# A change to a kernel

A Trainium2 kernel in Tile for eight cores. Each change is traced through the code before it is run; then its result is given, and at the end why.

## The inputs

From the reference program:

~~~python
kernel_name = 'mk_macaron_d1_jaxref_r8_2fffa6'
~~~

The reference program's inputs, by name, type and shape, before any split over the cores:

~~~text
L0_attn_hidden_states: bfloat16 [8, 256, 512]
L0_attn_Wq: bfloat16 [4096, 512]
L0_attn_Wk: bfloat16 [1024, 512]
L0_attn_Wv: bfloat16 [1024, 512]
L0_attn_Wo: bfloat16 [512, 4096]
L0_ffn_router_w: bfloat16 [512, 16]
L0_ffn_router_b: bfloat16 [16]
L0_ffn_router_bias: bfloat16 [16]
L0_ffn_ew1: bfloat16 [16, 512, 128]
L0_ffn_eb1: bfloat16 [16, 128]
L0_ffn_ew2: bfloat16 [16, 512, 128]
L0_ffn_eb2: bfloat16 [16, 128]
L0_ffn_ew3: bfloat16 [16, 128, 512]
L0_ffn_eb3: bfloat16 [16, 512]
L0_ffn_sw1: bfloat16 [512, 256]
L0_ffn_sb1: bfloat16 [256]
L0_ffn_sw2: bfloat16 [512, 256]
L0_ffn_sb2: bfloat16 [256]
L0_ffn_sw3: bfloat16 [256, 512]
L0_ffn_sb3: bfloat16 [512]
~~~

## The kernel

This version passes the check below.

~~~python
import numpy as np
import ml_dtypes
import concourse.tile as tile
import concourse.bass as bass
from concourse import mybir
from concourse.kernels.custom_comms.operand import get_peer_info
from concourse.libnrt import PhysicalAddress, logical_to_physical_core_id
BF = mybir.dt.bfloat16
F32 = mybir.dt.float32
U32 = mybir.dt.uint32
I32 = mybir.dt.int32
ACTF = mybir.ActivationFunctionType
ALU = mybir.AluOpType
AX = mybir.AxisListType
ET = mybir.EngineType
S, E, H, KV, D = 256, 512, 32, 8, 128
NE, INTER, SI = 16, 128, 256
WARM0, WARM1, WARM2, WARM3 = 40, 4, 26, 5
NS = 5
SCALE = 1.0 / float(np.sqrt(D))
NEG = -1e30
WHY = "an index that max_index found in a row of 16"
WHYN = "a count of 16 flags"
def input_shard_spec():
    return {"L0_attn_hidden_states": (("core_a", "core_b", "hbm"), None, None)}
def kernel(tc, ins, outs):
    nc = tc.nc
    out = outs[0]
    x_in = ins["L0_attn_hidden_states"]
    def I(k):
        h = ins["L0_ffn_" + k]
        return h[tuple(slice(None) for _ in h.shape)]
    Wq, Wk, Wv, Wo = (ins["L0_attn_W" + c] for c in "qkvo")
    inv = 1.0 / (10000.0 ** (np.arange(0, D, 2, dtype=np.float32) / D))
    ang = np.arange(S, dtype=np.float32)[None, :] * inv[:, None]
    ang = np.concatenate([ang, ang], 0)
    sgn = np.concatenate([np.ones((64, 1)), -np.ones((64, 1))], 0)
    tabs = np.stack([np.cos(ang), np.sin(ang) * sgn], 1).astype(ml_dtypes.bfloat16)
    tabs_d = nc.inline_tensor(tabs, name="rope_tabs")
    ii = np.arange(128)
    mA = np.where(ii[None, :] >= ii[:, None], 0.0, NEG)
    mB = np.where(ii[None, :] <= ii[:, None], 0.0, NEG)
    eye = np.eye(128)
    io = np.concatenate([np.tile(np.arange(16)[None], (128, 1)), np.arange(128)[:, None], np.full((128, 1), -0.5)], 1)
    cst = np.concatenate([eye, np.ones((128, 16)), 2 * eye, io, 0.5 * eye, 4 * eye], 1).astype(ml_dtypes.bfloat16)
    cst_d = nc.inline_tensor(cst, name="cst_tab")
    msk = np.concatenate([np.tile(mA, 4), np.tile(mB, 4)], 1).astype(ml_dtypes.bfloat16)
    msk_d = nc.inline_tensor(msk, name="msk_tab")
    with (
        tc.sbuf_pool(name="w", bufs=1) as W,
        tc.sbuf_pool(name="a", bufs=1) as A,
        tc.sbuf_pool(name="t", bufs=2) as T,
        tc.psum_pool(name="ps", bufs=4) as PS,
        tc.psum_pool(name="tp", bufs=2) as PT,
        tc.psum_pool(name="acc", bufs=2) as PA,
    ):
        zero = W.tile([128, 128], BF, name="zero")
        nc.vector.memset(zero[:], 0.0)
        tiny = W.tile([128, 1], F32, name="tiny")
        nc.scalar.activation(tiny[:], zero[:, 0:1], ACTF.Exp)
        x = [A.tile([128, E], BF, name=f"x{t}") for t in range(2)]
        for t in range(2):
            nc.sync.dma_start(x[t][:], x_in[0, t * 128:(t + 1) * 128, :])
        cs = W.tile([128, 546], BF, name="cs")
        nc.sync.dma_start(cs[:], cst_d[:])
        ident, ones, ident2, identh, ident4 = cs[:, 0:128], cs[:, 128:144], cs[:, 144:272], cs[:, 290:418], cs[:, 418:546]
        rw = W.tile([128, 4, NE], BF, name="rw")
        nc.sync.dma_start(rw[:], I("router_w").rearrange("(p c) e -> p c e", c=4))
        rbb = W.tile([128, 2, NE], BF, name="rbb")
        nc.sync.dma_start(rbb[:, 0, :], I("router_b")[None, :].broadcast_to([128, NE]))
        nc.sync.dma_start(rbb[:, 1, :], I("router_bias")[None, :].broadcast_to([128, NE]))
        iot = W.tile([128, 18], F32, name="iot")
        nc.gpsimd.tensor_copy(iot[:], cs[:, 272:290])
        iota, iotap = iot[:, 0:16], iot[0:16, 16:17]
        mhalf_t = W.tile([128, 1], F32, name="mhalf")
        nc.vector.memset(mhalf_t[:], -0.5)
        mhalf = mhalf_t[:]
        sb = W.tile([2, 2, 128], BF, name="sb")
        nc.gpsimd.dma_start(sb[:, 0, :], I("sb1").rearrange("(a b) -> a b", b=128))
        nc.gpsimd.dma_start(sb[:, 1, :], I("sb2").rearrange("(a b) -> a b", b=128))
        sw1 = W.tile([128, 4, SI], BF, name="sw1")
        sw2 = W.tile([128, 4, SI], BF, name="sw2")
        sw3 = W.tile([128, 2, E], BF, name="sw3")
        nc.sync.dma_start(sw1[:], I("sw1").rearrange("(p c) i -> p c i", c=4))
        nc.sync.dma_start(sw2[:], I("sw2").rearrange("(p c) i -> p c i", c=4))
        nc.sync.dma_start(sw3[:], I("sw3").rearrange("(k p) e -> p k e", p=128))
        eb = W.tile([16, 2, 128], BF, name="eb")
        nc.sync.dma_start(eb[:, 0, :], I("eb1"))
        nc.sync.dma_start(eb[:, 1, :], I("eb2"))
        b3 = W.tile([17, E], BF, name="b3")
        nc.sync.dma_start(b3[0:16, :], I("eb3"))
        nc.sync.dma_start(b3[16:17, :], I("sb3")[None, :])
        b3x2 = W.tile([17, E], BF, name="b3x2")
        msk_t = W.tile([128, 1024], BF, name="msk")
        mask = [msk_t[:, 0:512], msk_t[:, 512:1024]]
        tabs_t = W.tile([128, 2, S], BF, name="tabs")
        big = W.tile([128, 3, NE, E], BF, name="big")
        bigf = big[:].rearrange("p a b c -> p (a b c)")
        WvT = bigf[:, 0:4096].rearrange("p (c n) -> p c n", c=4)
        WkT = bigf[:, 4096:8192].rearrange("p (c n) -> p c n", c=4)
        WqT = [bigf[:, 8192 + 2048 * g:8192 + 2048 * (g + 1)].rearrange("p (c n) -> p c n", c=4) for g in range(KV)]
        WoT = W.tile([128, KV, 4, E], BF, name="WoT")
        nc.sync.dma_start_transpose(WvT, Wv[:, :])
        def load_attn_weights():
            nc.sync.dma_start_transpose(WkT, Wk[:, :])
            for g in range(KV + 4):
                if g < KV:
                    nc.sync.dma_start_transpose(WqT[g], Wq[g * 512:(g + 1) * 512, :])
                if g == 0:
                    nc.sync.dma_start(tabs_t[:], tabs_d[:])
                    nc.sync.dma_start(msk_t[:], msk_d[:])
                if g >= 4:
                    nc.sync.dma_start_transpose(WoT[:, g - 4], Wo[:, (g - 4) * 512:(g - 3) * 512])
        def psum(shape, dt, name):
            return PS.tile(shape, dt, name=name, tag="ps")
        def warm(n):
            wp = psum([128, 128], F32, "warm")
            for _ in range(n):
                nc.tensor.matmul(wp[:], lhsT=zero[:], rhs=zero[:], start=True, stop=True)
        warm(WARM0)
        sbT = W.tile([128, 4], F32, name="sbT")
        sbh = W.tile([128, 2], F32, name="sbh")
        def shared_bias():
            sb_ps = psum([128, 4], F32, "sb_ps")
            for j in range(2):
                nc.tensor.matmul(sb_ps[:, 2 * j:2 * j + 2], lhsT=sb[:, j, :], rhs=ident[0:2, 0:2], start=True, stop=True)
            nc.vector.tensor_copy(sbT[:], sb_ps[:])
            nc.vector.tensor_scalar(sbh[:], sb_ps[:, 0:2], 0.5, None, ALU.mult)
        def layernorm_steps(src, strided, dst, eps=1e-5, copy=None, on_act=False):
            st = T.tile([128, 6], F32, name="st")
            nc.vector.bn_stats(st[:], src)
            if copy is not None:
                nc.scalar.copy(copy, src)
                src = copy
            if on_act:
                yield
            mv = T.tile([128, 2], F32, name="mv")
            nc.vector.bn_aggr(mv[:], st[:])
            ve = T.tile([128, 1], F32, name="ve")
            nc.vector.tensor_scalar(ve[:], mv[:, 1:2], eps, None, ALU.add)
            yield
            rstd = T.tile([128, 1], F32, name="rstd")
            nc.gpsimd.tensor_tensor(rstd[:], ve[:], mhalf, ALU.pow)
            yield
            xn = T.tile([128, E], BF, name="xn")
            nc.vector.tensor_scalar(xn[:], src, mv[:, 0:1], rstd[:], ALU.subtract, ALU.mult)
            yield
            tp = PT.tile([128, 4, 128], BF, name="tpx", tag="tp")
            for c in range(4):
                src_c = xn[:].rearrange("p (q c) -> p c q", c=4)[:, c, :] if strided else xn[:, c * 128:(c + 1) * 128]
                nc.tensor.transpose(tp[:, c, :], src_c, ident)
            yield
            (nc.scalar.copy if on_act else nc.vector.tensor_copy)(dst, tp[:])
            yield
        class FFN:
            def __init__(self, srcs, tag, resident, copies=None, steps=False):
                self.steps = self.route(srcs, tag, resident, copies or [None] * len(srcs))
                self.hs = [[] for _ in srcs]
                self.acc = [None] * len(srcs)
                if not steps:
                    for _ in self.steps:
                        pass
            def route(self, srcs, tag, resident, copies):
                self.nt, self.tag, self.resident = nt, _, _ = len(srcs), tag, resident
                self.n = n = 128 * nt
                self.xT = A.tile([128, 4, n], BF, name="xT_" + tag)
                self.gT = A.tile([17, n], BF, name="gT_" + tag)
                lns = [layernorm_steps(srcs[t], True, self.xT[:, :, t * 128:(t + 1) * 128], copy=copies[t]) for t in range(nt)]
                for _ in range(5):
                    for ln in lns:
                        next(ln)
                    yield
                lg = psum([128, nt, NE], F32, "lg")
                for t in range(nt):
                    for c in range(4):
                        nc.tensor.matmul(lg[:, t, :], lhsT=self.xT[:, c, t * 128:(t + 1) * 128], rhs=rw[:, c, :],
                                         start=(c == 0), stop=(c == 3))
                yield "logits"
                l = T.tile([128, nt, NE], F32, name="l" + str(nt))
                nc.vector.tensor_tensor(l[:], lg[:], rbb[:, 0:1, :].broadcast_to([128, nt, NE]), ALU.add)
                nm = T.tile([128, nt], F32, name="nm" + str(nt))
                nc.vector.tensor_reduce(nm[:], l[:], axis=AX.X, op=ALU.max, negate=True)
                yield "maxed"
                ex = T.tile([128, nt, NE], F32, name="ex" + str(nt))
                sm = T.tile([128, nt], F32, name="sm" + str(nt))
                for t in range(nt):
                    nc.scalar.activation(ex[:, t, :], l[:, t, :], ACTF.Exp, bias=nm[:, t:t + 1], accum_out=sm[:, t:t + 1])
                yield
                rs = T.tile([128, nt], F32, name="rs" + str(nt))
                nc.vector.reciprocal(rs[:], sm[:])
                sc = T.tile([128, nt, NE], F32, name="sc" + str(nt))
                m8 = T.tile([128, nt, 8], F32, name="m8" + str(nt))
                i8 = T.tile([128, nt, 8], U32, name="i8" + str(nt))
                for t in range(nt):
                    nc.vector.scalar_tensor_tensor(sc[:, t, :], ex[:, t, :], rs[:, t:t + 1], rbb[:, 1, :], ALU.mult, ALU.add)
                for t in range(nt):
                    nc.vector.max(m8[:, t, :], sc[:, t, :])
                for t in range(nt):
                    nc.vector.max_index(i8[:, t, :], m8[:, t, :], sc[:, t, :])
                oh = T.tile([128, nt, 2, NE], BF, name="oh" + str(nt))
                nc.vector.tensor_tensor(oh[:], iota[:, None, None, :].broadcast_to([128, nt, 2, NE]),
                                        i8[:, :, 0:2, None].broadcast_to([128, nt, 2, NE]), ALU.is_equal)
                nz = T.tile([128, nt, NE], BF, name="nz" + str(nt))
                nc.vector.tensor_tensor(nz[:], oh[:, :, 0, :], oh[:, :, 1, :], ALU.add)
                yield
                cn = psum([16, NE], F32, "cn")
                for t in range(nt):
                    nc.tensor.matmul(cn[:], lhsT=ones, rhs=nz[:, t, :], start=(t == 0), stop=(t == nt - 1))
                gab = T.tile([128, nt, 2, NE], F32, name="gab" + str(nt))
                nc.vector.tensor_tensor(gab[:], oh[:], m8[:, :, 0:2, None].broadcast_to([128, nt, 2, NE]), ALU.mult)
                gate = T.tile([128, nt, 17], BF, name="gate" + str(nt))
                nc.gpsimd.memset(gate[:, :, 16:17], 1.0)
                nc.vector.tensor_tensor(gate[:, :, 0:16], gab[:, :, 0, :], gab[:, :, 1, :], ALU.add)
                yield "counted"
                key = T.tile([16, NE], F32, name="key")
                nc.vector.scalar_tensor_tensor(key[:], cn[:], 32.0, iota[0:16, :], ALU.mult, ALU.add)
                self.ixlo = A.tile([16, 8], U32, name="ixlo_" + tag)
                self.idx = idx = A.tile([16, 16], U32, name="idx_" + tag)
                k8 = T.tile([16, 8], F32, name="k8")
                nc.vector.max(k8[:], key[:])
                nc.vector.max_index(self.ixlo[:], k8[:], key[:])
                self.regs = {}
                key2 = T.tile([16, NE], F32, name="key2")
                nc.vector.match_replace(key2[:], k8[:], key[:], -1.0)
                self.nf = T.tile([16, NE], F32, name="nf")
                nact = T.tile([16, 1], F32, name="nact")
                nc.vector.tensor_scalar(self.nf[:], key[:], 31.5, 0.0, ALU.is_gt, ALU.add, accum_out=nact[:])
                k8b = T.tile([16, 8], F32, name="k8b")
                nc.vector.max(k8b[:], key2[:])
                self.ni = A.tile([16, 1], I32, name="ni_" + tag)
                nc.vector.tensor_copy(self.ni[:], nact[:])
                nc.vector.max_index(idx[:, 8:16], k8b[:], key2[:])
                nc.vector.tensor_copy(idx[:, 0:8], self.ixlo[:])
                self.P = A.tile([16, 16], BF, name="P_" + tag)
                nc.vector.tensor_scalar(self.P[:], idx[:], iotap, None, ALU.is_equal)
                yield "ranked"
                gps = PT.tile([17, n], BF, name="gps", tag="tp")
                for t in range(nt):
                    nc.tensor.transpose(gps[:, t * 128:(t + 1) * 128], gate[:, t, :], ident)
                self.G = A.tile([128, NE, n], BF, name="G_" + tag, tag={"f1": "qT", "f20": "G", "f21": "kT"}[tag])
                yield
                bps = psum([128, 2, 16], F32, "bps")
                for j in range(2):
                    nc.tensor.matmul(bps[:, j, :], lhsT=eb[:, j, :], rhs=self.P[:], start=True, stop=True)
                nc.vector.tensor_copy(self.gT[:], gps[:])
                yield
                self.bT = A.tile([128, 2, 16], F32, name="bT_" + tag)
                nc.vector.tensor_copy(self.bT[:], bps[:])
                self.bh = A.tile([128, 16], F32, name="bh_" + tag)
                nc.vector.tensor_scalar(self.bh[:], bps[:, 0, :], 0.5, None, ALU.mult)
                self.w = {}
            def load_regs(self, s0, n):
                _, vals = nc.values_load_multi_w_load_instructions(
                    (self.ixlo if s0 + n <= 8 else self.idx)[0:1, s0:s0 + n], engines=[ET.PE] if self.resident else [ET.SP], min_val=0,
                    max_val=NE - 1, skip_runtime_bounds_check_because=WHY)
                for j, v in enumerate(vals):
                    self.regs[s0 + j] = v
                    if self.resident:
                        self.w[s0 + j] = [big[:, k, bass.ds(v, 1), :].rearrange("p o i -> p (o i)") for k in range(3)]
            def load(self, s, e=None):
                e = self.regs[s] if e is None else e
                w = W.tile([128, 3, E], BF, name=f"slot{s}_{self.tag}", tag=f"sl{s}")
                for j, nm in enumerate(("ew1", "ew2")):
                    nc.sync.dma_start(w[:, j, :].rearrange("p (c i) -> p c i", c=4),
                                  I(nm)[bass.ds(e, 1)].rearrange("o (p c) i -> p (o c) i", c=4))
                self.last_load = nc.sync.dma_start(w[:, 2, :], I("ew3")[bass.ds(e, 1)].rearrange("o p e -> p (o e)"))
                self.w[s] = [w[:, k, :] for k in range(3)]
            def gates(self, s0, ns):
                n = self.n
                per = 512 // n
                for s in range(s0, s0 + ns, per):
                    per = min(per, s0 + ns - s)
                    gp = psum([128, per, n], F32, "gp")
                    for j in range(per):
                        nc.tensor.matmul(gp[:, j, :], lhsT=self.P[:, s + j:s + j + 1].broadcast_to([16, 128]),
                                         rhs=self.gT[0:16, :], start=True, stop=True)
                    nc.scalar.copy(self.G[:, s:s + per, :], gp[:])
            def hidden(self, ts, w1, w2, bh, b1, b2, w3, g, spread=False):
                lo, n = ts[0] * 128, 128 * len(ts)
                hp = psum([128, 2, n], F32, "hp")
                for j, w in enumerate((w1, w2)):
                    for c in range(4):
                        nc.tensor.matmul(hp[:, j, :], lhsT=w(c), rhs=self.xT[:, c, lo:lo + n],
                                         start=(c == 0), stop=(c == 3))
                if not self.resident:
                    s1 = T.tile([128, n], BF, name="s1", bufs=2)
                    nc.scalar.activation(s1[:], hp[:, 0, :], ACTF.Silu, bias=b1)
                    return ts, hp, s1, None, b2, w3, g
                za = T.tile([128, n], F32, name="za", bufs=3)
                nc.scalar.activation(za[:], hp[:, 0, :], ACTF.Identity, bias=b1)
                if g is not None:
                    gz = T.tile([128, n], F32, name="gz", bufs=3)
                    nc.gpsimd.tensor_tensor(gz[:], za[:], g, ALU.mult)
                    za = gz
                th = T.tile([128, n], F32, name="th", bufs=3)
                nc.scalar.activation(th[:], hp[:, 0, :], ACTF.Tanh, bias=bh, scale=0.5)
                if spread:
                    hb = T.tile([128, n], F32, name="hb", bufs=2)
                    nc.scalar.activation(hb[:], hp[:, 1, :], ACTF.Identity, bias=b2)
                    u = T.tile([128, n], F32, name="zz", bufs=2)
                    nc.gpsimd.tensor_tensor(u[:], za[:], hb[:], ALU.mult)
                    return ts, None, u, th, b2, w3, None
                return ts, hp, za, th, b2, w3, None
            def hidden_fin(self, unit):
                ts, hp, ag, th, b2, w3, g = unit
                n = 128 * len(ts)
                if th is not None and hp is None:
                    u = ag
                elif th is not None:
                    u = T.tile([128, n], F32, name="zz", bufs=2)
                    nc.vector.scalar_tensor_tensor(u[:], hp[:, 1, :], b2, ag[:], ALU.add, ALU.mult)
                hh = T.tile([128, n], BF, name="hh", tag="hh" if g is not None else "hhs", bufs=4)
                if th is not None:
                    nc.vector.scalar_tensor_tensor(hh[:], th[:], 1.0, u[:], ALU.add, ALU.mult)
                else:
                    nc.vector.scalar_tensor_tensor(hh[:], hp[:, 1, :], b2, ag[:], ALU.add, ALU.mult)
                if g is not None:
                    hg = T.tile([128, n], BF, name="hg", bufs=5)
                    nc.vector.tensor_tensor(hg[:], hh[:], g, ALU.mult)
                    hh = hg
                for j, t in enumerate(ts):
                    self.hs[t].append((hh[:, j * 128:(j + 1) * 128], w3))
            def down(self, t, stop=False):
                for k, (hh, w3) in enumerate(self.hs[t]):
                    nc.tensor.matmul(self.acc[t][:], lhsT=hh, rhs=w3, start=False,
                                     stop=stop and k == len(self.hs[t]) - 1)
                self.hs[t] = []
            def shared(self, ts, k):
                for t in ts:
                    if self.acc[t] is None:
                        self.acc[t] = PA.tile([128, E], F32, name="facc", tag="acc")
                return self.hidden(ts, lambda c: sw1[:, c, k * 128:(k + 1) * 128], lambda c: sw2[:, c, k * 128:(k + 1) * 128],
                                   sbh[:, k:k + 1], sbT[:, k:k + 1], sbT[:, 2 + k:3 + k], sw3[:, k, :], None)
            def slot(self, ts, s, spread=False):
                w = self.w[s]
                return self.hidden(ts, lambda c: w[0][:, c * 128:(c + 1) * 128], lambda c: w[1][:, c * 128:(c + 1) * 128],
                                   self.bh[:, s:s + 1], self.bT[:, 0, s:s + 1], self.bT[:, 1, s:s + 1], w[2],
                                   self.G[:, s, ts[0] * 128:(ts[-1] + 1) * 128], spread)
            def any_slot(self, i):
                Ps = T.tile([16, 1], BF, name="Ps")
                nc.vector.tensor_copy(Ps[:], self.P[:, bass.ds(i, 1)])
                bs = T.tile([128, 3], F32, name="bs")
                for j in range(2):
                    nc.vector.tensor_copy(bs[:, j:j + 1], self.bT[:, j, bass.ds(i, 1)])
                nc.vector.tensor_copy(bs[:, 2:3], self.bh[:, bass.ds(i, 1)])
                ix = T.tile([1, 1], U32, name="ix")
                nc.vector.tensor_copy(ix[:], self.idx[0:1, bass.ds(i, 1)])
                e = nc.values_load(ix[0:1, 0:1], engines=[ET.PE] if self.resident else [ET.SP], min_val=0,
                                   max_val=NE - 1, skip_runtime_bounds_check_because=WHY)
                if self.resident:
                    w = [big[:, k, bass.ds(e, 1), :].rearrange("p o i -> p (o i)") for k in range(3)]
                else:
                    self.load("x", e)
                    w = self.w["x"]
                n = self.n
                gp = psum([128, n], F32, "gp")
                nc.tensor.matmul(gp[:], lhsT=Ps[:].broadcast_to([16, 128]), rhs=self.gT[0:16, :], start=True, stop=True)
                g = T.tile([128, n], BF, name="g1")
                nc.scalar.copy(g[:], gp[:])
                ts = list(range(self.nt))
                self.hidden_fin(self.hidden(
                    ts, lambda c: w[0][:, c * 128:(c + 1) * 128], lambda c: w[1][:, c * 128:(c + 1) * 128],
                    bs[:, 2:3], bs[:, 0:1], bs[:, 1:2], w[2], g[:]))
                for t in ts:
                    self.down(t)
            def bias3(self, t, stop=False):
                nc.tensor.matmul(self.acc[t][:], lhsT=self.gT[:, t * 128:(t + 1) * 128], rhs=(b3x2 if self.resident else b3)[:],
                                 start=False, stop=stop)
        x2 = [A.tile([128, E], BF, name=f"x2_{t}") for t in range(2)]
        def rest(fs, ni):
            n_act = nc.values_load(ni[0:1, 0:1], min_val=0, max_val=NE, skip_runtime_bounds_check_because=WHYN)
            with tc.If(n_act > NS):
                for f in fs:
                    held, f.hs = f.hs, [[] for _ in f.hs]
                    if f.resident:
                        f.load_regs(NS, 2)
                    f.gates(NS, 2)
                    for s in range(NS, NS + 2):
                        f.hidden_fin(f.slot(list(range(f.nt)), s))
                        for t in range(f.nt):
                            f.down(t)
                    f.hs = held
                with tc.If(n_act > NS + 2):
                    with tc.For_i(NS + 2, n_act, 1) as i:
                        for f in fs:
                            held, f.hs = f.hs, [[] for _ in f.hs]
                            f.any_slot(i)
                            f.hs = held
        f1 = FFN([x[0][:], x[1][:]], "f1", False, steps=True)
        def f1_route():
            for k, mark in enumerate(f1.steps):
                if k == 2:
                    shared_bias()
                if mark == "logits":
                    sh0 = f1.shared([0, 1], 0)
                    warm(14)
                if mark == "counted":
                    sh1 = f1.shared([0, 1], 1)
                    warm(4)
                if mark == "ranked":
                    f1.hidden_fin(sh0)
            f1.hidden_fin(sh1)
            for t in range(2):
                nc.tensor.matmul(f1.acc[t][:], lhsT=ident2, rhs=x[t][:], start=True, stop=False)
        with tc.manual_schedule(engines={ET.PE, ET.DVE}):
            f1_route()
        f1.load_regs(0, NS + 2)
        for s in range(NS + 2):
            f1.load(s)
        with tc.issue_after(f1.last_load.ins):
            load_attn_weights()
        rest([f1], f1.ni)
        xaT = A.tile([128, 4, S], BF, name="xaT")
        with tc.manual_schedule(engines={ET.PE, ET.DVE}):
            f1.gates(0, NS)
            for t in range(2):
                f1.down(t)
                f1.bias3(t)
            units = []
            for s in range(NS):
                if s < 1:
                    warm(WARM1)
                units.append(f1.slot([0, 1], s))
                if s > 0:
                    for t in range(2):
                        f1.down(t)
                    f1.hidden_fin(units[s - 1])
            for t in range(2):
                f1.down(t)
            f1.hidden_fin(units[-1])
            warm(8)
            for t in range(2):
                f1.down(t, stop=True)
            ln0, ln1 = (layernorm_steps(f1.acc[t][:], False, xaT[:, :, t * 128:(t + 1) * 128], 4e-5, x2[t][:], True)
                        for t in range(2))
            next(ln0)
            next(ln0)
            next(ln0)
            next(ln1)
            next(ln0)
            next(ln1)
            next(ln1)
            warm(WARM2)
            next(ln0)
            next(ln0)
            next(ln1)
            next(ln1)
            next(ln1)
        v = A.tile([128, 2, KV * D], BF, name="v")
        def v_proj(t, n):
            pv = psum([128, 512], F32, "pv")
            for c in range(4):
                nc.tensor.matmul(pv[:], lhsT=xaT[:, c, t * 128:(t + 1) * 128], rhs=WvT[:, c, n * 512:(n + 1) * 512],
                                 start=(c == 0), stop=(c == 3))
            nc.scalar.copy(v[:, t, n * 512:(n + 1) * 512], pv[:])
            yield
        cosb = tabs_t[:, 0:1, :].broadcast_to([128, 2, S])
        sinb = tabs_t[:, 1:2, :].broadcast_to([128, 2, S])
        def proj_rope(w, dst, scale, split=1, add_eng=nc.gpsimd):
            pq = psum([128, 2, S], F32, "pq")
            n = S if split == 1 else 128
            for t in range(split):
                for j in range(2):
                    for c in range(4):
                        nc.tensor.matmul(pq[:, j, t * n:(t + 1) * n], lhsT=w[:, c, j * 128:(j + 1) * 128],
                                         rhs=xaT[:, c, t * n:(t + 1) * n], start=(c == 0), stop=(c == 3))
            raw = T.tile([128, 2, S], BF, name="raw", bufs=5)
            nc.scalar.activation(raw[:], pq[:], ACTF.Copy, scale=scale)
            yield
            qc = T.tile([128, 2, S], BF, name="qc", bufs=3)
            nc.vector.tensor_tensor(qc[:], raw[:], cosb, ALU.mult)
            qs = T.tile([128, 2, S], BF, name="qs", bufs=3)
            nc.vector.tensor_tensor(qs[0:64], raw[64:128], sinb[64:128], ALU.mult)
            nc.vector.tensor_tensor(qs[64:128], raw[0:64], sinb[0:64], ALU.mult)
            add_eng.tensor_tensor(dst, qc[:], qs[:], ALU.add)
        kT = A.tile([128, KV, S], BF, name="kT")
        qT = A.tile([128, H, S], BF, name="qT")
        oacc = {}
        x3 = [A.tile([128, E], BF, name=f"x3_{t}") for t in range(2)]
        def k_proj(j, **kw):
            return proj_rope(WkT[:, :, j * 256:(j + 1) * 256], kT[:, 2 * j:2 * j + 2, :], 1.0, 2, **kw)
        def q_proj(g, j, **kw):
            return proj_rope(WqT[g][:, :, j * 256:(j + 1) * 256], qT[:, g * 4 + 2 * j:g * 4 + 2 * j + 2, :], SCALE, **kw)
        def all_of(*gens):
            for gen in gens:
                for _ in gen:
                    pass
        seq = [(g, 0) for g in range(KV)] + [(g, 1) for g in range(KV)]
        N = len(seq)
        sps, nms, prs, pns, pts, ats = {}, {}, {}, {}, {}, {}
        v_at = {0: (1, 0), 1: (1, 1), 3: (0, 0), 4: (0, 1)}
        def scores(i):
            g, b = seq[i]
            qs_, ks_ = b * 128, (1 - b) * 128
            sps[i] = sp = psum([128, 4, 128], F32, "sp")
            nc.tensor.matmul(sp[:].rearrange("p h q -> p (h q)"), lhsT=ident, rhs=mask[b], start=True, stop=True)
            for h in range(4):
                nc.tensor.matmul(sp[:, h, :], lhsT=qT[:, g * 4 + h, qs_:qs_ + 128], rhs=kT[:, g, ks_:ks_ + 128],
                                 start=False, stop=True, skip_group_check=True)
        def rowmax(i):
            nms[i] = nmx = T.tile([128, 4], F32, name="nmx", bufs=4)
            nc.vector.tensor_reduce(nmx[:], sps[i][:], axis=AX.X, op=ALU.max, negate=True)
        def expo(i):
            sp = sps.pop(i)
            nmx = nms.pop(i)
            p = T.tile([128, 4, 128], BF, name="p", bufs=3)
            sums = T.tile([128, 4], F32, name="sums", bufs=4)
            for h in range(4):
                nc.scalar.activation(p[:, h, :], sp[:, h, :], ACTF.Exp, bias=nmx[:, h:h + 1],
                                     accum_out=sums[:, h:h + 1])
            prs[i] = p, sums
        def norm(i):
            p, sums = prs.pop(i)
            rec = T.tile([128, 4], F32, name="rec", bufs=4)
            nc.vector.reciprocal(rec[:], sums[:])
            pns[i] = pn = T.tile([128, 4, 128], BF, name="pn", bufs=3)
            for h in (3, 0, 1, 2):
                (nc.gpsimd if seq[i][1] == 1 and h == 3 else nc.vector).tensor_scalar(pn[:, h, :], p[:, h, :], rec[:, h:h + 1], None, ALU.mult)
        def transp(i):
            pn = pns.pop(i)
            pT_ps = PT.tile([128, 4, 128], BF, name="pT_ps", tag="tp")
            for h in (0, 1, 2, 3):
                nc.tensor.transpose(pT_ps[:, h, :], pn[:, h, :], ident)
            pts[i] = pT = T.tile([128, 512], BF, name="pT", bufs=3)
            nc.scalar.copy(pT[:], pT_ps[:].rearrange("p h q -> p (h q)"))
        def av(i):
            g, b = seq[i]
            ps = PT.tile([128, 4, 128], F32, name="av", tag="tp")
            nc.tensor.matmul(ps[:].rearrange("p h q -> p (h q)"), lhsT=v[:, 1 - b, g * 128:(g + 1) * 128], rhs=pts.pop(i)[:],
                             start=True, stop=True)
            ats[i] = aT = T.tile([128, 4, 128], BF, name="aT", bufs=4)
            if b == 0:
                nc.scalar.copy(aT[:], ps[:])
            else:
                nc.vector.tensor_copy(aT[:], ps[:])
        def wo(i):
            g, b = seq[i]
            aT = ats.pop(i)
            if g == 0:
                oacc[b] = PA.tile([128, E], F32, name="oacc", tag="acc")
                nc.tensor.matmul(oacc[b][:], lhsT=identh, rhs=x2[b][:], start=True, stop=False)
            for h in range(4):
                nc.tensor.matmul(oacc[b][:], lhsT=aT[:, h, :], rhs=WoT[:, g, h, :],
                                 start=False, stop=(g == KV - 1 and h == 3))
        def experts(k):
            nm = ("ew1", "ew2", "ew3")[k]
            for e0 in range(0, NE, 4):
                if k < 2:
                    nc.sync.dma_start(big[:, k, e0:e0 + 4, :].rearrange("p e (c i) -> p e c i", c=4),
                                      I(nm)[e0:e0 + 4].rearrange("e (p c) i -> p e c i", c=4))
                else:
                    nc.sync.dma_start(big[:, k, e0:e0 + 4, :], I(nm)[e0:e0 + 4].rearrange("e p n -> p e n"))
        all_of(k_proj(0, add_eng=nc.vector), q_proj(0, 0, add_eng=nc.vector), q_proj(0, 1), k_proj(1), q_proj(1, 0), q_proj(1, 1),
               k_proj(2), q_proj(2, 0), q_proj(2, 1), k_proj(3))
        f2 = []
        old = []
        units = []
        route_at = {(KV + 4, 1), (KV + 4, 2), (KV + 5, 0), (KV + 5, 1), (KV + 5, 2), (KV + 6, 0), (KV + 6, 1),
                    (KV + 6, 2), (KV + 7, 1), (KV + 8, 0), (KV + 8, 1), (KV + 9, 0), (KV + 9, 1), (KV + 9, 2)}
        def route_step(i, j):
            if (i, j) == (KV + 4, 1):
                f2.append(FFN([oacc[0][:]], "f20", True, [x3[0][:]], steps=True))
            if (i, j) in route_at:
                next(f2[0].steps, None)
        def unit(k):
            units.append(f2[0].shared([0], k) if k < 2 else f2[0].slot([0], k - 2, True))
        def fin(k):
            f2[0].hidden_fin(units[k])
        def ffn_jobs(i):
            f20 = f2[0]
            if i == N + 2:
                wo(N - 2)
                all_of(f20.steps)
                f20.load_regs(0, NS)
                f20.gates(0, NS)
                unit(0)
                wo(N - 1)
        with tc.manual_schedule(engines={ET.PE, ET.Activation, ET.DVE, ET.Pool}):
            for i in range(N + 3):
                gens = []
                if i in v_at:
                    gens.append(v_proj(*v_at[i]))
                if i + 3 < KV:
                    gens += [q_proj(i + 3, 0), q_proj(i + 3, 1)]
                if i < N:
                    scores(i)
                    rowmax(i)
                    expo(i)
                if 0 <= i - 1 < N:
                    norm(i - 1)
                all_of(*old)
                for gen in gens[:1]:
                    next(gen)
                route_step(i, 0)
                if 0 <= i - 5 < N:
                    wo(i - 5)
                if 0 <= i - 2 < N:
                    transp(i - 2)
                route_step(i, 1)
                for gen in gens[1:]:
                    next(gen)
                old = gens
                if 0 <= i - 3 < N:
                    av(i - 3)
                route_step(i, 2)
                if i == KV:
                    nc.vector.tensor_scalar(b3x2[:], b3[:], 2.0, None, ALU.mult)
                if i > N:
                    ffn_jobs(i)
                if i in (2, 5, 7):
                    experts({2: 1, 5: 0, 7: 2}[i])
            f20, f21 = f2[0], FFN([oacc[1][:]], "f21", True, [x3[1][:]], steps=True)
            f2.append(f21)
            def chain():
                next(f21.steps, None)
            chain()
            chain()
            nc.tensor.matmul(f20.acc[0][:], lhsT=ident4, rhs=x3[0][:], start=True, stop=False)
            unit(1)
            fin(0)
            unit(2)
            chain()
            chain()
            fin(1)
            unit(3)
            chain()
            f20.down(0)
            chain()
            fin(2)
            unit(4)
            chain()
            chain()
            fin(3)
            f20.down(0)
            unit(5)
            chain()
            v0 = f21.shared([0], 0)
            nc.tensor.matmul(f21.acc[0][:], lhsT=ident4, rhs=x3[1][:], start=True, stop=False)
            chain()
            unit(6)
            fin(4)
            f20.down(0)
            chain()
            chain()
            v1 = f21.shared([0], 1)
            fin(5)
            f21.hidden_fin(v0)
            chain()
            chain()
            f20.down(0)
            f21.down(0)
            fin(6)
            f21.gates(0, NS)
            warm(WARM3)
            f21.hidden_fin(v1)
            f21.bias3(0)
            f20.down(0)
            f21.down(0)
            warm(WARM3)
            all_of(f21.steps)
            f21.load_regs(0, NS)
        mine = [A.tile([128, E], BF, name=f"mine{t}") for t in range(2)]
        every = [WoT[:, 2 * t:2 * t + 2].rearrange("p g h e -> p (g h) e") for t in range(2)]
        nimax = A.tile([16, 1], I32, name="nimax")
        nc.vector.tensor_tensor(nimax[:], f2[0].ni[:], f2[1].ni[:], ALU.max)
        rest(f2, nimax)
        with tc.collective(replica_groups=[list(range(8))], shared_outs=every, sems=4) as cc:
            def routes(arm):
                rank = arm.logical % 8
                pas = [PhysicalAddress.from_phys(logical_to_physical_core_id(arm.logical - rank + r, arm.node_id_4),
                                                 node_id=arm.node_id_4) for r in range(8)]
                return rank, [get_peer_info(pa, pas[0]) for pa in pas]
            def send(t):
                for arm in tc.SwitchCoreId([ET.Pool]):
                    rank, peers = routes(arm)
                    if rank:
                        to = peers[rank]
                        cc.remote_dma(every[t][:, rank], mine[t][:], remote_sem=cc.sems[2 * t + rank // 4], pid=to.peer_pid,
                                      routing_id=to.peer_routing_id, dma_engine_mask=to.peer_dma_mask)
                    elif t == 0:
                        cc.wait_entry_barrier(synchronizes=[every[0]])
            def store():
                for arm in tc.SwitchCoreId([ET.Pool, ET.SP]):
                    rank, peers = routes(arm)
                    if rank == 0:
                        for t in range(2):
                            nc.sync.dma_start(out[0, t * 128:(t + 1) * 128, :], mine[t][:])
                            for k, (a, b) in enumerate(((1, 4), (4, 8))):
                                cc.wait_inc(cc.sems[2 * t + k], sum(bin(p.peer_dma_mask).count("1") for p in peers[a:b]),
                                            acquire=[every[t][:, a:b]])
                                nc.sync.dma_start(out[a:b, t * 128:(t + 1) * 128, :].rearrange("r p e -> p r e"),
                                                  every[t][:, a:b])
            with tc.manual_schedule(engines={ET.PE, ET.Activation, ET.DVE}):
                units = []
                for s in range(NS):
                    units.append(f21.slot([0], s))
                    if s == 0:
                        f20.bias3(0, True)
                        nc.scalar.activation(mine[0][:], f20.acc[0][:], ACTF.Copy, scale=0.25)
                        send(0)
                    f21.down(0)
                    if s > 0:
                        f21.hidden_fin(units[s - 1])
                f21.hidden_fin(units[-1])
                f21.down(0, stop=True)
                nc.scalar.activation(mine[1][:], f21.acc[0][:], ACTF.Copy, scale=0.25)
            send(1)
            store()
~~~

## The check

Each version is built for the chip and then run in the instruction-level simulator with its race detector on. The run must end, and the outputs must be finite and agree with the reference within bounds. A version can fail by a data race, a semaphore race, a deadlock, NaN or inf, wrong values, a read of memory that it has not written, or a refusal by the build. The simulator fills memory that was never written with NaN and refuses most reads of bytes that still belong to an earlier tile. Tile gives a tile its slot at its first write; tiles of one tag take their slots in the order in which the code first writes them, while other ready work may be reordered; a deadlock over slots is found when the kernel is built.

## Change 1, to the kernel above

~~~diff
--- before.py
+++ after.py
@@ -16,6 +16,7 @@
 S, E, H, KV, D = 256, 512, 32, 8, 128
 NE, INTER, SI = 16, 128, 256
 WARM0, WARM1, WARM2, WARM3 = 40, 4, 26, 5
+DM = 6
 NS = 5
 SCALE = 1.0 / float(np.sqrt(D))
 NEG = -1e30
@@ -493,20 +494,26 @@
             g, b = seq[i]
             qs_, ks_ = b * 128, (1 - b) * 128
             sps[i] = sp = psum([128, 4, 128], F32, "sp")
-            nc.tensor.matmul(sp[:].rearrange("p h q -> p (h q)"), lhsT=ident, rhs=mask[b], start=True, stop=True)
+            if i < DM:
+                nc.tensor.matmul(sp[:].rearrange("p h q -> p (h q)"), lhsT=ident, rhs=mask[b], start=True, stop=True)
             for h in range(4):
                 nc.tensor.matmul(sp[:, h, :], lhsT=qT[:, g * 4 + h, qs_:qs_ + 128], rhs=kT[:, g, ks_:ks_ + 128],
-                                 start=False, stop=True, skip_group_check=True)
+                                 start=i >= DM, stop=True, skip_group_check=True)
         def rowmax(i):
             nms[i] = nmx = T.tile([128, 4], F32, name="nmx", bufs=4)
-            nc.vector.tensor_reduce(nmx[:], sps[i][:], axis=AX.X, op=ALU.max, negate=True)
+            if i < DM:
+                nc.vector.tensor_reduce(nmx[:], sps[i][:], axis=AX.X, op=ALU.max, negate=True)
+            else:
+                for h in range(4):
+                    nc.vector.tensor_tensor_reduce(sps[i][:, h, :], sps[i][:, h, :], mask[seq[i][1]][:, 0:128], -1.0, 3e38,
+                                                   ALU.add, ALU.min, nmx[:, h:h + 1])
         def expo(i):
             sp = sps.pop(i)
             nmx = nms.pop(i)
             p = T.tile([128, 4, 128], BF, name="p", bufs=3)
             sums = T.tile([128, 4], F32, name="sums", bufs=4)
             for h in range(4):
-                nc.scalar.activation(p[:, h, :], sp[:, h, :], ACTF.Exp, bias=nmx[:, h:h + 1],
+                nc.scalar.activation(p[:, h, :], sp[:, h, :], ACTF.Exp, bias=nmx[:, h:h + 1], scale=1.0 if i < DM else -1.0,
                                      accum_out=sums[:, h:h + 1])
             prs[i] = p, sums
         def norm(i):
@@ -514,8 +521,8 @@
             rec = T.tile([128, 4], F32, name="rec", bufs=4)
             nc.vector.reciprocal(rec[:], sums[:])
             pns[i] = pn = T.tile([128, 4, 128], BF, name="pn", bufs=3)
-            for h in (3, 0, 1, 2):
-                (nc.gpsimd if seq[i][1] == 1 and h == 3 else nc.vector).tensor_scalar(pn[:, h, :], p[:, h, :], rec[:, h:h + 1], None, ALU.mult)
+            for h in (2, 3, 0, 1):
+                (nc.gpsimd if i >= KV and h >= 2 else nc.vector).tensor_scalar(pn[:, h, :], p[:, h, :], rec[:, h:h + 1], None, ALU.mult)
         def transp(i):
             pn = pns.pop(i)
             pT_ps = PT.tile([128, 4, 128], BF, name="pT_ps", tag="tp")
@@ -529,7 +536,7 @@
             nc.tensor.matmul(ps[:].rearrange("p h q -> p (h q)"), lhsT=v[:, 1 - b, g * 128:(g + 1) * 128], rhs=pts.pop(i)[:],
                              start=True, stop=True)
             ats[i] = aT = T.tile([128, 4, 128], BF, name="aT", bufs=4)
-            if b == 0:
+            if i < 3:
                 nc.scalar.copy(aT[:], ps[:])
             else:
                 nc.vector.tensor_copy(aT[:], ps[:])
@@ -555,10 +562,10 @@
         f2 = []
         old = []
         units = []
-        route_at = {(KV + 4, 1), (KV + 4, 2), (KV + 5, 0), (KV + 5, 1), (KV + 5, 2), (KV + 6, 0), (KV + 6, 1),
-                    (KV + 6, 2), (KV + 7, 1), (KV + 8, 0), (KV + 8, 1), (KV + 9, 0), (KV + 9, 1), (KV + 9, 2)}
+        route_at = {(KV + 5, 1), (KV + 5, 2), (KV + 6, 0), (KV + 6, 2), (KV + 7, 0), (KV + 7, 1), (KV + 7, 2),
+                    (KV + 8, 0), (KV + 8, 1), (KV + 9, 1), (KV + 9, 2), (KV + 10, 0), (KV + 10, 1)}
         def route_step(i, j):
-            if (i, j) == (KV + 4, 1):
+            if (i, j) == (KV + 5, 1):
                 f2.append(FFN([oacc[0][:]], "f20", True, [x3[0][:]], steps=True))
             if (i, j) in route_at:
                 next(f2[0].steps, None)
@@ -637,27 +644,18 @@
             v0 = f21.shared([0], 0)
             nc.tensor.matmul(f21.acc[0][:], lhsT=ident4, rhs=x3[1][:], start=True, stop=False)
             chain()
-            unit(6)
             fin(4)
             f20.down(0)
-            chain()
-            chain()
-            v1 = f21.shared([0], 1)
+            warm(WARM3)
+            chain()
+            chain()
             fin(5)
             f21.hidden_fin(v0)
             chain()
             chain()
-            f20.down(0)
-            f21.down(0)
-            fin(6)
-            f21.gates(0, NS)
-            warm(WARM3)
-            f21.hidden_fin(v1)
-            f21.bias3(0)
             f20.down(0)
             f21.down(0)
             warm(WARM3)
-            all_of(f21.steps)
             f21.load_regs(0, NS)
         mine = [A.tile([128, E], BF, name=f"mine{t}") for t in range(2)]
         every = [WoT[:, 2 * t:2 * t + 2].rearrange("p g h e -> p (g h) e") for t in range(2)]
@@ -691,17 +689,22 @@
                                 nc.sync.dma_start(out[a:b, t * 128:(t + 1) * 128, :].rearrange("r p e -> p r e"),
                                                   every[t][:, a:b])
             with tc.manual_schedule(engines={ET.PE, ET.Activation, ET.DVE}):
-                units = []
+                f21.bias3(0)
+                unit(6)
+                units2 = [f21.shared([0], 1)]
+                f21.gates(0, NS)
+                fin(6)
                 for s in range(NS):
-                    units.append(f21.slot([0], s))
+                    units2.append(f21.slot([0], s))
                     if s == 0:
+                        f20.down(0)
                         f20.bias3(0, True)
                         nc.scalar.activation(mine[0][:], f20.acc[0][:], ACTF.Copy, scale=0.25)
                         send(0)
                     f21.down(0)
-                    if s > 0:
-                        f21.hidden_fin(units[s - 1])
-                f21.hidden_fin(units[-1])
+                    f21.hidden_fin(units2[s])
+                f21.down(0)
+                f21.hidden_fin(units2[-1])
                 f21.down(0, stop=True)
                 nc.scalar.activation(mine[1][:], f21.acc[0][:], ACTF.Copy, scale=0.25)
             send(1)
~~~

### Trace

1. Hunks in diff order.
- `DM = 6`: a new constant.
- `scores`: the mask matmul runs only for `i < DM`; the four head matmuls take `start=i >= DM`. Touches tag `ps`.
- `rowmax`: for `i >= DM`, four `tensor_tensor_reduce` calls write `sps[i]` in place and fill `nmx`.
- `expo`: activation scale is -1.0 for `i >= DM`.
- `norm`: heads 2 and 3 go to GpSimd for `i >= KV`.
- `av`: copies move to VectorE from i = 3.
- `route_at`: 13 entries, and f20 is built at (13,1).
- Tail: unit(6), `v1`, `f21.gates`, `f21.bias3` and `all_of(f21.steps)` leave the first manual block; one warm moves to an earlier place in it.
- Collective block: the moved pieces are rebuilt with `units2`.

2. Do four `start=True` matmuls in one bank destroy each other? `sp` is [128,4,128] F32, 2048 bytes, one bank. For i = 6, head 0 writes columns 0–127 and sets their bits; head 1 clears all the bits of the bank and overwrites columns 128–255. The Trainium skill's PSUM page says that `first_mm` clears bits and not data. Each column is written once and nothing accumulates later, so no sum is lost. For i = 5 the mask matmul starts and the heads accumulate, as before.

3. Is the reduce legal, and is its arithmetic right? `tensor_tensor_reduce(sps[i][:, h, :], sps[i][:, h, :], mask[...][:, 0:128], -1.0, 3e38, ALU.add, ALU.min, nmx[:, h:h+1])` has one PSUM input and one SBUF input; the PSUM page's limit is one PSUM tensor input. The output is fp32 in PSUM, a 4-byte dtype. Both operands start at partition 0. Reading the operands as out, in0, in1, scale, initial value, op0, op1, accumulator, the tile becomes -(s+m), and `nmx` becomes min(3e38, -(s+m)) = -max. The builder's signature is not printed, so this reading rests on the operands' order and their consistent use.

Then exp(-1·(-(s+m)) + nmx) = exp(s+m-max). Masked entries hold +1e30, scale to -1e30 and give 0. `mA` and `mB` are each tiled four times, so columns 0:128 serve every head. `msk_t` is loaded early. For i = 6 and 7 b is 0, from 8 on b is 1, and `seq[i][1]` follows that.

4. Can ScalarE read the bank while VectorE still writes it? All four reduces stand before `expo(i)` in the code, and Tile serializes two engines on one bank within a tensor. The `nmx` columns add a true dependency as well.

5. `norm`: GpSimd reads `p` and `rec` and writes `pn`, all SBUF. `transp` reads `pn` by head, so it depends on both writers. The VectorE copy in `av` reads PSUM fp32 and writes bf16 SBUF, which is legal.

6. Is f20 built after oacc[0] is complete? `wo(7)` runs at outer i = 12 with stop; f20's first step is at (13,1). `oacc[1]` is first written at i = 13 by `wo(8)` in the second `acc` slot. `f20.acc` is first written by the `ident4` matmul after the loop, when oacc[0]'s readers are already in the code.

7. Are 13 steps enough? `route` gives 5 LayerNorm yields, then logits, maxed, ex, nz, counted, ranked, G, gT: 13 yields, and a 14th `next` runs to the end. The 14th comes from `all_of(f20.steps)` in `ffn_jobs(18)`, before `load_regs`. Closed.

8. Tag `tp` has two slots; can the new steps block it? Step 4 (`tpx` transposes) is at (14,2), after av(11); step 5 (its copy) is at (15,0), before transp(13). No `tp` tile lies between. `gps` is written at (18,0) and copied at (18,1); transp(16) does not exist, and av(15) comes after. `lg` is written at (15,1), read at (15,2); `cn` at (17,1), read at (17,2). Tag `ps` has four slots. No cycle.

9. Does f21 finish without `all_of(f21.steps)`? Counting `chain()`: 2, 4, 5, 6, 8, 9, 10, then 12 after the new warm, 14 after `f21.hidden_fin(v0)`. The 14th sets `bT`, `bh` and `self.w = {}`; `load_regs(0, NS)` follows and fills `w`. Complete.

10. `rest(f2, nimax)` now runs before `f21.gates(0, NS)`. f21.G (tag `kT`) therefore gets its first write inside `tc.If(n_act > NS)`, by `f.gates(NS, 2)`. If the branch is skipped, is the old `kT` still being read when G is written outside? The outer write is `nc.scalar.copy(self.G..., gp[:])`, which needs its gp matmul; PE matmuls complete in program order, and all score matmuls precede it. Those in turn waited for kT's writers. Every byte read by `slot(s)` for s = 0..4 is written by that gates call (s = 0–3, then 4). f1.G has the same first write inside the branch, though no earlier tile in its tag, so the builder's handling here is only partly shown.

11. Pending lists across `rest`: fin(5) is followed by `f20.down(0)` and v0 by `f21.down(0)`, so both are empty. f20.w[4] now lives across the branch: one more PE value beside f21's five. How many registers remain is not shown.

12. Collective block. `units` holds indices 0..5, is no longer rebound, and unit(6) appends index 6, slot 4 of f20. `fin(6)` finds it. units2 = [shared 1]. s = 0: slot 0 appended, f20.down takes slot 4, `bias3(0, True)` stops, mine[0] is copied, shared 1 is finished. s = 1: shared 1 goes down, slot 0 is finished. s = 4: slot 4 appended, slot 3 finished. After: down slot 3, finish slot 4, down with stop. Both accumulators get two shared halves, five slots, the bias and the residual.

13. Slots there: `ps` order is hp6, hp-shared, gp, gp, hp0 (reusing hp6, freed by `hb`), hp1 (after shared 1 is finished). `th` has three: th6 is freed by fin(6), the shared one at s = 0, before th1 and th2 need them. `zz` has two and `hhs` four; both drain in order. send(0) on Pool depends on mine[0], hence on Pool's own u of unit 6, so it cannot go ahead of it. Semaphore counts in `store` are unchanged.

14. Weighing: no lost term, no slot cycle, no unordered access appeared. The riskiest new access is f21.G's outer write after a skipped branch, closed by `f21.gates(0, NS)` standing behind PE's in-order matmuls. Remaining doubt lies in the reduce's unseen signature and the tile first written inside the branch. The forecast is a pass.

Verdict before the run: it passes the check (chance of passing: 77 in 100).

### Result

The version passed the check.

## Why change 1 passed

A near version deadlocked:

~~~text
concourse.bass_interp.DeadlockException: Deadlock detected!
Tile th_2065 (needed by I-2066, InstActivation from kernel.py::297) is waiting for a slot of tag 'th' (without tag= or offset=, a tile's tag is its name) of pool 't' (bufs=3); all of that tag's slots are held by th_1961, th_1991, th_2014.
If the tiles on a line above must be live at the same time, raise bufs= for their tag or give some of them another tag.
Core 0, ins I-2096, BassTileConditionalBlock from kernel.py::373 deadlocked waiting for instruction I-2066, InstActivation from kernel.py::297 to start in instruction I-2096
[cut]
~~~

From that version to this one:

~~~diff
--- before.py
+++ after.py
@@ -645,12 +645,15 @@
             nc.tensor.matmul(f21.acc[0][:], lhsT=ident4, rhs=x3[1][:], start=True, stop=False)
             chain()
-            unit(6)
             fin(4)
             f20.down(0)
-            chain()
-            chain()
-            chain()
-            chain()
-            v1 = f21.shared([0], 1)
+            warm(WARM3)
+            chain()
+            chain()
+            fin(5)
+            f21.hidden_fin(v0)
+            chain()
+            chain()
+            f20.down(0)
+            f21.down(0)
             warm(WARM3)
             f21.load_regs(0, NS)
@@ -687,27 +690,18 @@
                                                   every[t][:, a:b])
             with tc.manual_schedule(engines={ET.PE, ET.Activation, ET.DVE}):
-                jobs = [lambda: fin(5), lambda: f21.hidden_fin(v0), lambda: fin(6), lambda: f21.hidden_fin(v1)]
-                units2 = []
                 f21.bias3(0)
+                unit(6)
+                units2 = [f21.shared([0], 1)]
+                f21.gates(0, NS)
+                fin(6)
                 for s in range(NS):
                     units2.append(f21.slot([0], s))
                     if s == 0:
-                        f21.gates(0, NS)
-                        jobs[0]()
-                        jobs[1]()
-                    if s == 1:
-                        jobs[2]()
-                        f20.down(0)
-                        f21.down(0)
-                        f21.hidden_fin(units2[0])
-                        jobs[3]()
-                    if s == 2:
                         f20.down(0)
                         f20.bias3(0, True)
                         nc.scalar.activation(mine[0][:], f20.acc[0][:], ACTF.Copy, scale=0.25)
                         send(0)
-                    if s >= 2:
-                        f21.down(0)
-                        f21.hidden_fin(units2[s - 1])
+                    f21.down(0)
+                    f21.hidden_fin(units2[s])
                 f21.down(0)
                 f21.hidden_fin(units2[-1])
~~~

The change could most easily have broken at `rest(f2, nimax)`. A unit whose `hidden` call runs before the conditional and whose `hidden_fin` runs after it holds a `th` buffer across the conditional, and `th` has `bufs=3`.

In the near version, `unit(6)` and `v1 = f21.shared([0], 1)` stood before `rest`. `fin(5)`, `f21.hidden_fin(v0)`, `fin(6)` and `f21.hidden_fin(v1)` stood after it, in `jobs`. Four units (5, v0, 6, v1) were then open with three slots. The message names three holders (th_1961, th_1991, th_2014) and a fourth, th_2065, needed by I-2066. The message does not name the units, but the code's order does: units 0 to 4 are finished by then, and tiles of one tag are first written in code order, so the holders are units 5, v0 and 6, and th_2065 is v1's. The conditional I-2096 waits for I-2066, for which a slot is freed only by `fin(5)`, `f21.hidden_fin(v0)` or `fin(6)`, all behind that conditional.

In this version `fin(5)` and `f21.hidden_fin(v0)` precede `rest`, and `unit(6)` and the second shared half follow it, so no `th` tile is open at the conditional. The base kernel likewise ran `fin(6)` and `f21.hidden_fin(v1)` before `rest`. The rule of three slots comes from the code and the message.

The trace in hindsight. The forecast was right. 

Steps 11 and 13 carry the deciding point only in part. Step 11 notes that `fin(5)` and v0 are finished before `rest`, but uses this for the pending `hs` lists. Step 13 counts `th` slots only inside the collective block. No step counts open `th` tiles across the conditional, which is where the near version stuck.

The recounts hold: 13 route entries, 14 chains, two gate tiles, `th` at most two open in the last block.

Step 3 rests on the unprinted signature of `tensor_tensor_reduce`, step 10 on the builder's handling of a tile first written in a branch, step 11 on an unseen register limit. The pass settles these for the build and simulator, not for the chip.

To carry over. When half-finished units are moved across a Tile conditional, count, for each tag they hold, the tiles open at that point whose last reader stands after it, and compare the count with `bufs`, leaving slots for the tiles that the conditional's own body writes in that tag.
